# Per-half weight splitting at start-up, an earlier si scaling on the Scalar engine, and the last batch's g1 low-part work moved from GpSimd to the Vector engine

A Trainium2 kernel in raw Bass, reviewed for correctness before it was run.

## The reference

~~~python
import numpy as np
import jax
import jax.numpy as jnp
def _softmax(x, axis=-1):
    return jax.nn.softmax(x, axis=axis)
def _gelu(x):
    return jax.nn.gelu(x, approximate=True)
def _silu(x):
    return jax.nn.silu(x)
def _sigmoid(x):
    return jax.nn.sigmoid(x)
def _layernorm(x, axis=-1, eps=1e-05):
    m = jnp.mean(x, axis=axis, keepdims=True)
    v = jnp.var(x, axis=axis, keepdims=True)
    return (x - m) / jnp.sqrt(v + eps)
def _scatter_add(tgt, idx, src, axis=0):
    return tgt.at[idx].add(src)
def _segment_sum(src, seg, n):
    return jax.ops.segment_sum(src, seg, n)
kernel_name = 'mk_adj_resnorm_d1_adj_r2_c54ca4'
def setup_inputs(seed: int=0):
    np.random.seed(seed)
    _w = jnp.asarray
    def _rec_inputs():
        import jax
        import jax.numpy as jnp
        _gk = jax.random.key(seed)
        x = -0.0002928 + 1 * jax.random.normal(jax.random.fold_in(_gk, 1), (16, 512, 256), jnp.float32)
        _w = (1.0 + jnp.arange(512, dtype=jnp.float32)) ** (-0.5)
        _w = _w / _w.mean()
        _pij = jnp.clip(0.0078125 * _w[:, None] * _w[None, :], 0.0, 1.0)
        _a = jax.random.uniform(jax.random.fold_in(_gk, 2), (16, 512, 512)) < _pij
        _a = jnp.logical_or(_a, jnp.swapaxes(_a, -1, -2))
        _a = jnp.logical_or(_a, jnp.eye(512, dtype=bool))
        _af = _a.astype(jnp.float32)
        _af = _af * jax.random.uniform(jax.random.fold_in(_gk, 3), (16, 512, 512), jnp.float32, 0.05, 1)
        adj = _af
        return (x, adj)
    x, adj = _rec_inputs()
    def _L0_gnn_setup():
        import jax, jax.numpy as jnp
        import numpy as np
        B, N, DIN, DOUT, K = (4, 1024, 256, 256, 3)
        key = jax.random.key(seed)
        ks = jax.random.split(key, 8)
        X = jax.random.normal(ks[0], (B, N, DIN), dtype=jnp.float32)
        A = jax.random.uniform(ks[1], (B, N, N), dtype=jnp.float32)
        Wv = jax.random.normal(ks[2], (DIN, DOUT), dtype=jnp.float32) * 0.02
        bv = jax.random.normal(ks[3], (DOUT,), dtype=jnp.float32) * 0.02
        aw = jax.random.normal(ks[4], (2 * DOUT, 1), dtype=jnp.float32) * 0.05
        ab = jax.random.normal(ks[5], (1,), dtype=jnp.float32) * 0.05
        Wk = jax.random.normal(ks[6], (K, DIN, DOUT), dtype=jnp.float32) * 0.02
        bk = jax.random.normal(ks[7], (K, DOUT), dtype=jnp.float32) * 0.02
        return {'X': X, 'A': A, 'Wv': Wv, 'bv': bv, 'aw': aw, 'ab': ab, 'Wk': Wk, 'bk': bk}
    _L0_gnn_all = _L0_gnn_setup()
    _L0_gnn_in = {k: v for k, v in _L0_gnn_all.items() if k in ('Wv', 'bv', 'aw', 'ab', 'Wk', 'bk')}
    del _L0_gnn_all
    return {'x': x, 'adj': adj, 'L0_gnn_Wv': _L0_gnn_in['Wv'], 'L0_gnn_bv': _L0_gnn_in['bv'], 'L0_gnn_aw': _L0_gnn_in['aw'], 'L0_gnn_ab': _L0_gnn_in['ab'], 'L0_gnn_Wk': _L0_gnn_in['Wk'], 'L0_gnn_bk': _L0_gnn_in['bk']}
def reference(x, adj, L0_gnn_Wv, L0_gnn_bv, L0_gnn_aw, L0_gnn_ab, L0_gnn_Wk, L0_gnn_bk):
    import jax
    import jax.numpy as jnp
    def _L0_gnn_ref(X, A, Wv, bv, aw, ab, Wk, bk):
        import jax, jax.numpy as jnp
        import numpy as np
        B, N, DIN, DOUT, K = (4, 1024, 256, 256, 3)
        d = Wv.shape[1]
        Xw = X @ Wv + bv
        sj = Xw @ aw[:d, 0]
        si = Xw @ aw[d:, 0]
        e = jax.nn.leaky_relu(sj[:, None, :] + si[:, :, None] + ab[0], negative_slope=0.2)
        alpha_matrix = A * jnp.exp(e)
        transition = alpha_matrix / (jnp.sum(alpha_matrix, axis=-1, keepdims=True) + 1e-12)
        H = jnp.zeros(X.shape[:-1] + (d,), dtype=X.dtype)
        Xk = X
        for k in range(Wk.shape[0]):
            H = H + Xk @ Wk[k] + bk[k]
            Xk = jnp.einsum('bij,bjd->bid', transition, Xk)
        return jax.nn.relu(H)
    x = _layernorm(x + _L0_gnn_ref(x, adj, L0_gnn_Wv, L0_gnn_bv, L0_gnn_aw, L0_gnn_ab, L0_gnn_Wk, L0_gnn_bk), axis=-1)
    return x
_drawn_inputs = setup_inputs
def setup_inputs(seed=0):
    import zlib
    import numpy as np
    out = dict(_drawn_inputs(seed))
    spreads = {}
    factors = {'L0_gnn_Wv': 3.424, 'L0_gnn_bv': 21.532, 'L0_gnn_aw': 3.482}
    for name, (base, spread) in spreads.items():
        noise = np.random.default_rng([zlib.crc32(name.encode()), seed]).standard_normal(out[name].shape)
        drawn = base * np.exp(spread * noise) if base else spread * noise
        out[name] = jnp.asarray(drawn.astype(out[name].dtype))
    for name, factor in factors.items():
        out[name] = (out[name] * factor).astype(out[name].dtype)
    return out
~~~

## The kernel before

This version passed the check below.

~~~python
from collections import namedtuple
from contextlib import ExitStack
from concourse import mybir
ALU = mybir.AluOpType
ACT = mybir.ActivationFunctionType
F32 = mybir.dt.float32
F32R = mybir.dt.float32r
P = 128
SLOPE = 0.2
SUM_EPS = 1e-12
VAR_EPS = 1e-5
Batch = namedtuple("Batch", "at pair slot")
def batch(number):
    return Batch(number, number // 2, number % 2)
FIRST = batch(0)
SECOND = batch(1)
def in_loop(i, ahead):
    return Batch(2 * i + ahead, i + ahead // 2, ahead % 2)
def after(engine, semaphore, count):
    if not isinstance(count, int) or count > 0:
        engine.wait_ge(semaphore, count)
def gnn_resnorm(nc, x, adj, Wv, bv, aw, ab, Wk, bk, out):
    B, N, D = x.shape
    HOPS = Wk.shape[0]
    NT = N // P
    DT = D // P
    WA = 2 * D
    WB = D + 4
    SJ, SJ_REST, SI = D, D + 1, D + 2
    LAST = batch(B - 1)
    assert N == 4 * P and D == 2 * P and HOPS == 3 and B % 2 == 0
    with ExitStack() as ctx:
        def sb(name, shape, dt=F32):
            return ctx.enter_context(nc.sbuf_tensor(name, shape, dt))
        def psum(name, shape):
            return ctx.enter_context(nc.psum_tensor(name, shape, F32))
        def sem(name):
            return ctx.enter_context(nc.semaphore(name))
        hop_ps = psum("hop_ps", [P, 2, 512])
        feat_ps = psum("feat_ps", [P, 2, 512])
        adj_ps = psum("adj_ps", [P, 2, 512])
        xt_ps = psum("xt_ps", [P, 2, 512])
        ident = sb("ident", [P, P])
        minus_half = sb("minus_half", [P, NT])
        minus_one = sb("minus_one", [P, NT])
        var_eps = sb("var_eps", [P, NT])
        w_raw = sb("w_raw", [P, DT, WA + WB])
        w_high = sb("w_high", [P, DT, WA + WB], F32R)
        w_low = sb("w_low", [P, DT, WA + WB], F32R)
        wv_sb = sb("wv_sb", [P, DT, D])
        aw_row = sb("aw_row", [P, 2, D])
        bv_row = sb("bv_row", [P, D])
        bk_row = sb("bk_row", [P, HOPS, D])
        ab_col = sb("ab_col", [P, 1])
        scratch = sb("scratch", [P, 6, D])
        bias_sum = sb("bias_sum", [P, D])
        dots = sb("dots", [P, 4])
        bias_row = sb("bias_row", [P, WB])
        x_in = sb("x_in", [P, 2, NT, D])
        x_res = sb("x_res", [P, 2, NT, D])
        a_in = sb("a_in", [P, 2, NT, N])
        xt_high = sb("xt_high", [P, DT, N], F32R)
        xt_low = sb("xt_low", [P, DT, N], F32R)
        xw0 = sb("xw0", [P, 2, NT, WB])
        xw1 = sb("xw1", [P, NT, D])
        g2_high = sb("g2_high", [P, NT, D + 2], F32R)
        g2_low = sb("g2_low", [P, NT, D], F32R)
        si_slope = sb("si_slope", [P, N])
        expo = sb("expo", [P, NT, N])
        alpha = sb("alpha", [P, NT, N])
        alpha_high = sb("alpha_high", [P, 2, NT, N], F32R)
        alpha_low = sb("alpha_low", [P, 2, NT, N], F32R)
        rowsum = sb("rowsum", [P, NT])
        inv_sum = sb("inv_sum", [P, NT])
        g1 = sb("g1", [P, NT, D])
        g1_high = sb("g1_high", [P, NT, D], F32R)
        g1_low = sb("g1_low", [P, NT, D], F32R)
        h = sb("h", [P, 2, D])
        y = sb("y", [P, 2, NT, D])
        stats = sb("stats", [P, NT, 6])
        moments = sb("moments", [P, 2, NT, 2])
        neg_mean = sb("neg_mean", [P, NT])
        variance = sb("variance", [P, NT])
        inv_std = sb("inv_std", [P, 2, NT])
        shift = sb("shift", [P, 2, NT])
        ident_zeroed = sem("ident_zeroed")
        ident_made = sem("ident_made")
        ones_made = sem("ones_made")
        wv_loaded = sem("wv_loaded")
        wk_loaded = sem("wk_loaded")
        w0_loaded = sem("w0_loaded")
        rows_loaded = sem("rows_loaded")
        dots_made = sem("dots_made")
        w_folded = sem("w_folded")
        w_high_made = sem("w_high_made")
        w_split = sem("w_split")
        x_loaded = [sem(f"x_loaded{s}") for s in range(2)]
        a_loaded = [sem(f"a_loaded{s}") for s in range(2)]
        stored = [sem(f"stored{s}") for s in range(2)]
        xt_turned = sem("xt_turned")
        featB_done = sem("featB_done")
        featA_done = sem("featA_done")
        si_spread = sem("si_spread")
        adj_turned = sem("adj_turned")
        hop1_done = sem("hop1_done")
        hop2_done = sem("hop2_done")
        xt_high_made = sem("xt_high_made")
        g2_high_made = sem("g2_high_made")
        si_sloped = sem("si_sloped")
        expo_done = sem("expo_done")
        alpha_high_made = sem("alpha_high_made")
        g1_high_made = sem("g1_high_made")
        normalised = sem("normalised")
        xt_split = sem("xt_split")
        feat_out = [sem(f"feat_out{s}") for s in range(2)]
        hop_out = [sem(f"hop_out{s}") for s in range(2)]
        alpha_made = [sem(f"alpha_made{s}") for s in range(2)]
        scores_made = sem("scores_made")
        rowsum_made = sem("rowsum_made")
        inv_sum_made = sem("inv_sum_made")
        y_made = sem("y_made")
        stats_made = sem("stats_made")
        moments_made = sem("moments_made")
        variance_made = sem("variance_made")
        inv_std_made = sem("inv_std_made")
        shift_made = sem("shift_made")
        res_kept = sem("res_kept")
        alpha_split = sem("alpha_split")
        g1_split = sem("g1_split")
        x_d = x.rearrange("b (t p) d -> b p t d", p=P)
        a_d = adj.rearrange("b (t p) j -> b p t j", p=P)
        out_d = out.rearrange("b (t p) d -> b p t d", p=P)
        wk_d = Wk.rearrange("k (t p) e -> k p t e", p=P)
        wv_d = Wv.rearrange("(t p) e -> p t e", p=P)
        def si_rows(n):
            return hop_ps[:, 1, :] if n is FIRST else xt_ps[:, 0, :]
        block = ctx.enter_context(nc.Block())
        @block.sync
        def _(sp):
            def load_x(n):
                sp.dma_start(x_in[:, n.slot], x_d[n.at]).then_inc(x_loaded[n.slot], 16)
            def load_a(n):
                sp.dma_start(a_in[:, n.slot], a_d[n.at]).then_inc(a_loaded[n.slot], 16)
            def replace(n):
                m = Batch(n.at + 2, n.pair + 1, n.slot)
                sp.wait_ge(adj_turned, NT * (n.at + 1))
                load_a(m)
                sp.wait_ge(xt_turned, DT * (n.at + 1))
                sp.wait_ge(res_kept, n.at + 1)
                load_x(m)
            def store(b):
                sp.wait_ge(normalised, NT * (b.at + 1))
                sp.dma_start(out_d[b.at], y[:, b.slot]).then_inc(stored[b.slot], 16)
            load_x(batch(0))
            for c, k in enumerate((2, 1)):
                sp.dma_start(w_raw[:, :, c * D:(c + 1) * D], wk_d[k]).then_inc(wk_loaded, 16)
            sp.dma_start(wv_sb[:, :, :], wv_d).then_inc(wv_loaded, 16)
            sp.dma_start(w_raw[:, :, WA:WA + D], wk_d[0]).then_inc(w0_loaded, 16)
            load_a(batch(0))
            load_x(batch(1))
            load_a(batch(1))
            replace(batch(0))
            replace(batch(1))
            with sp.Fori(1, B // 2 - 1) as i:
                for ahead in range(2):
                    replace(in_loop(i, ahead))
                    store(in_loop(i, ahead - 2))
            for b in range(B - 4, B - 1):
                store(batch(b))
            for done, tiles in ((NT - 1, slice(0, NT - 1)), (NT, slice(NT - 1, NT))):
                sp.wait_ge(normalised, NT * LAST.at + done)
                sp.dma_start(out_d[LAST.at][:, tiles], y[:, LAST.slot, tiles]).then_inc(stored[LAST.slot], 16)
            sp.wait_ge(stored[0], 16 * (B // 2))
            sp.wait_ge(stored[1], 16 * (B // 2 + 1))
        @block.tensor
        def _(pe):
            def turn_x(m, dt):
                if dt == 0:
                    pe.wait_ge(x_loaded[m.slot], 16 * (m.pair + 1))
                    if m is not SECOND:
                        after(pe, scores_made, NT * m.at)
                else:
                    after(pe, xt_split, DT * m.at)
                for t in range(NT):
                    mm = pe.transpose(xt_ps[:, dt, t * P:(t + 1) * P],
                                      x_in[:, m.slot, t, dt * P:(dt + 1) * P], ident[:, :])
                mm.then_inc(xt_turned, 1)
            def split_product(ps, c0, c1, n, t, fresh):
                for dt in range(DT):
                    if fresh and t == 0:
                        pe.wait_ge(xt_split, DT * n.at + dt + 1)
                    xh = xt_high[:, dt, t * P:(t + 1) * P]
                    xl = xt_low[:, dt, t * P:(t + 1) * P]
                    pe.matmul(ps, xh, w_high[:, dt, c0:c1], start=(dt == 0), stop=False)
                    pe.matmul(ps, xh, w_low[:, dt, c0:c1], start=False, stop=False)
                    mm = pe.matmul(ps, xl, w_high[:, dt, c0:c1], start=False, stop=(dt == DT - 1))
                return mm
            def features_b(n, t):
                pe.wait_ge(feat_out[t % 2], 4 * n.at + (2 if n is FIRST else 0) + t // 2)
                split_product(feat_ps[:, t % 2, 0:WB], WA, WA + WB, n, t, n is not FIRST).then_inc(featB_done, 1)
            def features_a(n, t):
                after(pe, feat_out[t % 2], 4 * n.at + (0 if n is FIRST else 2) + t // 2)
                split_product(feat_ps[:, t % 2, 0:WA], 0, WA, n, t, n is FIRST).then_inc(featA_done, 1)
            def spread_si(n):
                done = 4 if n is FIRST else 4 * n.at + 2
                pe.wait_ge(feat_out[0], done)
                pe.wait_ge(feat_out[1], done)
                for t in range(NT):
                    mm = pe.transpose(si_rows(n)[:, t * P:(t + 1) * P],
                                      xw0[:, n.slot, t, SI:SI + 1].to_broadcast([P, P]), ident[:, :])
                mm.then_inc(si_spread, 1)
            def turn_adj(n, j):
                if j == 0:
                    pe.wait_ge(a_loaded[n.slot], 16 * (n.pair + 1))
                after(pe, alpha_made[j % 2], 2 * n.at + j // 2)
                for t in range(NT):
                    mm = pe.transpose(adj_ps[:, j % 2, t * P:(t + 1) * P],
                                      a_in[:, n.slot, t, j * P:(j + 1) * P], ident[:, :])
                mm.then_inc(adj_turned, 1)
            def hop1(b, t):
                if t == 0:
                    pe.wait_ge(feat_out[0], 4 * (b.at + 1))
                    pe.wait_ge(feat_out[1], 4 * (b.at + 1))
                after(pe, hop_out[t % 2], 4 * b.at + t // 2)
                ps = hop_ps[:, t % 2, :]
                for j in range(NT):
                    if t == 0:
                        pe.wait_ge(alpha_split, NT * b.at + j + 1)
                    ah = alpha_high[:, b.slot, j, t * P:(t + 1) * P]
                    al = alpha_low[:, b.slot, j, t * P:(t + 1) * P]
                    pe.matmul(ps[:, 0:D + 2], ah, g2_high[:, j, :], start=(j == 0), stop=False)
                    pe.matmul(ps[:, 0:D], ah, g2_low[:, j, :], start=False, stop=False)
                    mm = pe.matmul(ps[:, 0:D + 2], al, g2_high[:, j, :], start=False, stop=(j == NT - 1))
                mm.then_inc(hop1_done, 1)
            def hop2(b, t):
                pe.wait_ge(hop_out[t % 2], 4 * b.at + 2 + t // 2)
                ps = hop_ps[:, t % 2, 0:D]
                for j in range(NT):
                    if t == 0:
                        pe.wait_ge(g1_split, NT * b.at + j + 1)
                    ah = alpha_high[:, b.slot, j, t * P:(t + 1) * P]
                    al = alpha_low[:, b.slot, j, t * P:(t + 1) * P]
                    pe.matmul(ps, ah, g1_high[:, j, :], start=(j == 0), stop=False)
                    pe.matmul(ps, ah, g1_low[:, j, :], start=False, stop=False)
                    mm = pe.matmul(ps, al, g1_high[:, j, :], start=False, stop=(j == NT - 1))
                mm.then_inc(hop2_done, 1)
            def iteration(b, n=None, m=None):
                hop1(b, 0)
                hop1(b, 1)
                if n:
                    spread_si(n)
                hop1(b, 2)
                hop1(b, 3)
                if n:
                    for t in range(NT - 1):
                        features_a(n, t)
                        turn_adj(n, t)
                    features_a(n, NT - 1)
                if m:
                    turn_x(m, 0)
                    turn_x(m, 1)
                if n:
                    turn_adj(n, NT - 1)
                for t in range(NT):
                    hop2(b, t)
                    if m:
                        features_b(m, t)
            pe.wait_ge(ident_made, 1)
            turn_x(FIRST, 0)
            turn_x(FIRST, 1)
            pe.wait_ge(w_split, 1)
            for t in range(NT):
                features_a(FIRST, t)
            pe.wait_ge(w_split, 2)
            for t in range(NT):
                features_b(FIRST, t)
            spread_si(FIRST)
            turn_x(SECOND, 0)
            turn_x(SECOND, 1)
            turn_adj(FIRST, 0)
            turn_adj(FIRST, 1)
            features_b(SECOND, 0)
            features_b(SECOND, 1)
            turn_adj(FIRST, 2)
            features_b(SECOND, 2)
            turn_adj(FIRST, 3)
            features_b(SECOND, 3)
            pe.wait_ge(ones_made, 1)
            iteration(batch(0), batch(1), batch(2))
            iteration(batch(1), batch(2), batch(3))
            with pe.Fori(1, B // 2 - 1) as i:
                for ahead in range(2):
                    iteration(in_loop(i, ahead), in_loop(i, ahead + 1), in_loop(i, ahead + 2))
            iteration(batch(B - 2), batch(B - 1))
            iteration(LAST)
        @block.scalar
        def _(act):
            def high_x(m, dt):
                act.wait_ge(xt_turned, DT * m.at + dt + 1)
                act.copy(xt_high[:, dt, :], xt_ps[:, dt, :]).then_inc(xt_high_made, 1)
            def high_g2(n, t):
                act.wait_ge(featA_done, NT * n.at + t + 1)
                act.copy(g2_high[:, t, 0:D], feat_ps[:, t % 2, 0:D])
                act.copy(xw1[:, t, :], feat_ps[:, t % 2, D:2 * D]).then_inc(g2_high_made, 1)
            def slope_si(n):
                act.wait_ge(si_spread, n.at + 1)
                act.mul(si_slope[:, :], si_rows(n), SLOPE).then_inc(si_sloped, 1)
            def exponential(n, j):
                act.wait_ge(scores_made, NT * n.at + j + 1)
                act.activation(expo[:, j, :], expo[:, j, :], ACT.Exp,
                               bias=xw0[:, n.slot, j, SJ:SJ + 1]).then_inc(expo_done, 1)
            def high_alpha(n, j):
                act.wait_ge(alpha_made[j % 2], 2 * n.at + j // 2 + 1)
                act.copy(alpha_high[:, n.slot, j, :], alpha[:, j, :]).then_inc(alpha_high_made, 1)
            def high_g1(b, t):
                if t == 0:
                    after(act, hop2_done, NT * b.at)
                act.wait_ge(hop_out[t % 2], 4 * b.at + t // 2 + 1)
                act.copy(g1_high[:, t, :], g1[:, t, :]).then_inc(g1_high_made, 1)
            def normalise(b, part=0, tiles=range(NT)):
                act.wait_ge(shift_made, b.at + part + 1)
                for t in tiles:
                    act.activation(y[:, b.slot, t, :], y[:, b.slot, t, :], ACT.Identity,
                                   bias=shift[:, b.slot, t:t + 1],
                                   scale=inv_std[:, b.slot, t:t + 1]).then_inc(normalised, 1)
            def keep_residual(n):
                act.wait_ge(x_loaded[n.slot], 16 * (n.pair + 1))
                after(act, y_made, NT * (n.at - 1))
                act.copy(x_res[:, n.slot], x_in[:, n.slot]).then_inc(res_kept, 1)
            def iteration(b, n=None, m=None, last=None):
                high_g1(b, 0)
                high_g1(b, 1)
                if n:
                    slope_si(n)
                    exponential(n, 0)
                high_g1(b, 2)
                if n:
                    exponential(n, 1)
                high_g1(b, 3)
                if n:
                    high_g2(n, 0)
                    exponential(n, 2)
                    high_g2(n, 1)
                    exponential(n, 3)
                    high_alpha(n, 0)
                    high_g2(n, 2)
                    high_alpha(n, 1)
                    high_g2(n, 3)
                if m:
                    high_x(m, 0)
                    high_x(m, 1)
                if n:
                    high_alpha(n, NT - 2)
                    high_alpha(n, NT - 1)
                    keep_residual(n)
                if last:
                    normalise(last)
            act.dma_start(aw_row[:, :, :].rearrange("p m e -> p (m e)"),
                          aw.rearrange("e o -> (o e)").partition_broadcast(P)).then_inc(rows_loaded, 16)
            act.dma_start(bv_row[:, :], bv.partition_broadcast(P)).then_inc(rows_loaded, 16)
            act.dma_start(ab_col[:, :], ab.partition_broadcast(P)).then_inc(rows_loaded, 16)
            act.dma_start(bk_row[:, :, :].rearrange("p k e -> p (k e)"),
                          bk.rearrange("k e -> (k e)").partition_broadcast(P)).then_inc(rows_loaded, 16)
            act.preload_act_table(ACT.Exp)
            high_x(FIRST, 0)
            high_x(FIRST, 1)
            act.wait_ge(wk_loaded, 2 * 16)
            act.copy(w_high[:, :, 0:WA], w_raw[:, :, 0:WA]).then_inc(w_high_made, 1)
            act.wait_ge(w_folded, 1)
            act.copy(w_high[:, :, WA:], w_raw[:, :, WA:]).then_inc(w_high_made, 1)
            for t in range(NT):
                high_g2(FIRST, t)
            keep_residual(FIRST)
            slope_si(FIRST)
            high_x(SECOND, 0)
            high_x(SECOND, 1)
            exponential(FIRST, 0)
            exponential(FIRST, 1)
            high_alpha(FIRST, 0)
            exponential(FIRST, 2)
            high_alpha(FIRST, 1)
            exponential(FIRST, 3)
            high_alpha(FIRST, 2)
            high_alpha(FIRST, 3)
            iteration(batch(0), batch(1), batch(2))
            iteration(batch(1), batch(2), batch(3), batch(0))
            with act.Fori(1, B // 2 - 1) as i:
                for ahead in range(2):
                    iteration(in_loop(i, ahead), in_loop(i, ahead + 1), in_loop(i, ahead + 2),
                              in_loop(i, ahead - 1))
            iteration(batch(B - 2), batch(B - 1), None, batch(B - 3))
            iteration(LAST, None, None, batch(B - 2))
            normalise(LAST, 0, range(NT - 1))
            normalise(LAST, 1, [NT - 1])
        @block.vector
        def _(dve):
            def low_x(m, dt):
                dve.wait_ge(xt_high_made, DT * m.at + dt + 1)
                dve.tensor_tensor(xt_low[:, dt, :], xt_ps[:, dt, :], xt_high[:, dt, :].bitcast(F32),
                                  ALU.subtract).then_inc(xt_split, 1)
            def keep_xw0(n, t):
                dve.wait_ge(featB_done, NT * n.at + t + 1)
                dve.tensor_tensor(xw0[:, n.slot, t, :], feat_ps[:, t % 2, 0:WB], bias_row[:, :],
                                  ALU.add).then_inc(feat_out[t % 2], 1)
            def low_g2(n, t):
                dve.wait_ge(g2_high_made, NT * n.at + t + 1)
                dve.tensor_tensor(g2_low[:, t, :], feat_ps[:, t % 2, 0:D], g2_high[:, t, 0:D].bitcast(F32),
                                  ALU.subtract).then_inc(feat_out[t % 2], 1)
            def score(n, j):
                if j == 0:
                    dve.wait_ge(si_sloped, n.at + 1)
                    after(dve, alpha_made[0], 2 * n.at)
                    after(dve, alpha_made[1], 2 * n.at)
                dve.scalar_tensor_tensor(out=expo[:, j, :], in0=si_slope[:, :],
                                         scalar=xw0[:, n.slot, j, SJ_REST:SJ_REST + 1],
                                         in1=si_rows(n), op0=ALU.add,
                                         op1=ALU.max).then_inc(scores_made, 1)
            def make_alpha(n, j):
                if j == 0:
                    after(dve, alpha_split, NT * n.at)
                dve.wait_ge(adj_turned, NT * n.at + j + 1)
                dve.wait_ge(expo_done, NT * n.at + j + 1)
                dve.tensor_tensor(alpha[:, j, :], adj_ps[:, j % 2, :], expo[:, j, :],
                                  ALU.mult).then_inc(alpha_made[j % 2], 1)
            def leave_hop1(b, t):
                if t == 0:
                    after(dve, g1_split, NT * b.at)
                dve.wait_ge(hop1_done, NT * b.at + t + 1)
                dve.tensor_scalar(rowsum[:, t:t + 1], hop_ps[:, t % 2, D:D + 1], SUM_EPS, None,
                                  ALU.add).then_inc(rowsum_made, 1)
                dve.wait_ge(rowsum_made, NT * b.at + t + 1)
                dve.reciprocal(inv_sum[:, t:t + 1], rowsum[:, t:t + 1]).then_inc(inv_sum_made, 1)
                dve.wait_ge(inv_sum_made, NT * b.at + t + 1)
                dve.scalar_tensor_tensor(out=g1[:, t, :], in0=hop_ps[:, t % 2, 0:D],
                                         scalar=inv_sum[:, t:t + 1], in1=xw1[:, t, :],
                                         op0=ALU.mult, op1=ALU.add).then_inc(hop_out[t % 2], 1)
            def leave_hop2(b, t):
                dve.wait_ge(hop2_done, NT * b.at + t + 1)
                dve.scalar_tensor_tensor(out=h[:, t % 2, :], in0=hop_ps[:, t % 2, 0:D],
                                         scalar=inv_sum[:, t:t + 1], in1=xw0[:, b.slot, t, 0:D],
                                         op0=ALU.mult, op1=ALU.add).then_inc(hop_out[t % 2], 1)
            def add_residual(b, t):
                if t == 0:
                    after(dve, stored[b.slot], 16 * b.pair)
                    dve.wait_ge(res_kept, b.at + 1)
                dve.wait_ge(hop_out[t % 2], 4 * b.at + 2 + t // 2 + 1)
                dve.scalar_tensor_tensor(out=y[:, b.slot, t, :], in0=h[:, t % 2, :], scalar=0.0,
                                         in1=x_res[:, b.slot, t, :], op0=ALU.max,
                                         op1=ALU.add).then_inc(y_made, 1)
                dve.wait_ge(y_made, NT * b.at + t + 1)
                dve.bn_stats(stats[:, t, :], y[:, b.slot, t, :]).then_inc(stats_made, 1)
            def gather_moments(b, tiles=range(NT)):
                for t in tiles:
                    last = dve.bn_aggr(moments[:, b.slot, t, :], stats[:, t, :])
                last.then_inc(moments_made, 1)
            def iteration(b, n=None, m=None):
                leave_hop1(b, 0)
                leave_hop1(b, 1)
                if n:
                    score(n, 0)
                leave_hop1(b, 2)
                if n:
                    score(n, 1)
                leave_hop1(b, 3)
                if n:
                    score(n, 2)
                    low_g2(n, 0)
                    score(n, 3)
                    make_alpha(n, 0)
                    low_g2(n, 1)
                    make_alpha(n, 1)
                    low_g2(n, 2)
                    make_alpha(n, 2)
                    low_g2(n, 3)
                if m:
                    low_x(m, 0)
                    low_x(m, 1)
                if n:
                    make_alpha(n, NT - 1)
                for t in range(NT):
                    leave_hop2(b, t)
                    add_residual(b, t)
                    if t == NT - 1:
                        dve.wait_ge(stats_made, NT * (b.at + 1))
                    if m:
                        keep_xw0(m, t)
                    if b is LAST and t == NT - 2:
                        dve.wait_ge(stats_made, NT * b.at + NT - 1)
                        gather_moments(b, range(NT - 1))
                gather_moments(b, [NT - 1] if b is LAST else range(NT))
            dve.memset(bias_row[:, SI:WB], 0.0)
            dve.memset(w_raw[:, :, WA + SI + 1:WA + WB], 0.0)
            low_x(FIRST, 0)
            low_x(FIRST, 1)
            dve.wait_ge(w_high_made, 1)
            dve.tensor_tensor(w_low[:, :, 0:WA], w_raw[:, :, 0:WA], w_high[:, :, 0:WA].bitcast(F32),
                              ALU.subtract).then_inc(w_split, 1)
            dve.wait_ge(wv_loaded, 16)
            dve.wait_ge(rows_loaded, 4 * 16)
            for half, column in enumerate((WA + SJ, WA + SI)):
                for dt in range(DT):
                    dve.tensor_tensor_reduce(scratch[:, 3 * half + dt, :], wv_sb[:, dt, :], aw_row[:, half, :],
                                             1.0, 0.0, ALU.mult, ALU.add,
                                             w_raw[:, dt, column:column + 1]).then_inc(dots_made, 1)
                dve.tensor_tensor_reduce(scratch[:, 3 * half + 2, :], bv_row[:, :], aw_row[:, half, :],
                                         1.0, 0.0, ALU.mult, ALU.add,
                                         dots[:, half:half + 1]).then_inc(dots_made, 1)
            dve.tensor_tensor(bias_sum[:, :], bk_row[:, 0, :], bk_row[:, 1, :], ALU.add).then_inc(dots_made, 1)
            dve.wait_ge(dots_made, 6)
            dve.tensor_scalar(w_raw[:, :, WA + SJ_REST], w_raw[:, :, WA + SJ], SLOPE - 1.0, None, ALU.mult)
            dve.tensor_tensor(dots[:, 2:3], dots[:, 0:1], dots[:, 1:2], ALU.add).then_inc(dots_made, 1)
            dve.wait_ge(w0_loaded, 16)
            dve.wait_ge(dots_made, 8)
            dve.tensor_tensor(bias_row[:, SJ:SJ + 1], dots[:, 2:3], ab_col[:, :], ALU.add).then_inc(w_folded, 1)
            dve.tensor_tensor(bias_row[:, 0:D], bias_sum[:, :], bk_row[:, 2, :], ALU.add)
            dve.wait_ge(w_folded, 1)
            dve.tensor_scalar(bias_row[:, SJ_REST:SJ_REST + 1], bias_row[:, SJ:SJ + 1], SLOPE - 1.0, None,
                              ALU.mult).then_inc(w_folded, 1)
            dve.wait_ge(w_high_made, 2)
            dve.tensor_tensor(w_low[:, :, WA:], w_raw[:, :, WA:], w_high[:, :, WA:].bitcast(F32),
                              ALU.subtract).then_inc(w_split, 1)
            for t in range(NT):
                low_g2(FIRST, t)
            dve.wait_ge(w_folded, 2)
            for t in range(NT):
                keep_xw0(FIRST, t)
            score(FIRST, 0)
            low_x(SECOND, 0)
            score(FIRST, 1)
            low_x(SECOND, 1)
            make_alpha(FIRST, 0)
            keep_xw0(SECOND, 0)
            score(FIRST, 2)
            make_alpha(FIRST, 1)
            keep_xw0(SECOND, 1)
            score(FIRST, 3)
            make_alpha(FIRST, 2)
            keep_xw0(SECOND, 2)
            make_alpha(FIRST, 3)
            keep_xw0(SECOND, 3)
            iteration(batch(0), batch(1), batch(2))
            iteration(batch(1), batch(2), batch(3))
            with dve.Fori(1, B // 2 - 1) as i:
                for ahead in range(2):
                    iteration(in_loop(i, ahead), in_loop(i, ahead + 1), in_loop(i, ahead + 2))
            iteration(batch(B - 2), batch(B - 1))
            iteration(LAST)
        @block.gpsimd
        def _(pool):
            def low_g1(b, t):
                pool.wait_ge(g1_high_made, NT * b.at + t + 1)
                pool.tensor_tensor(g1_low[:, t, :], g1[:, t, :], g1_high[:, t, :].bitcast(F32),
                                   ALU.subtract).then_inc(g1_split, 1)
            def low_alpha(n, j):
                pool.wait_ge(alpha_high_made, NT * n.at + j + 1)
                pool.tensor_tensor(alpha_low[:, n.slot, j, :], alpha[:, j, :],
                                   alpha_high[:, n.slot, j, :].bitcast(F32),
                                   ALU.subtract).then_inc(alpha_split, 1)
            def norm_factors(b, part=0, tiles=slice(0, NT)):
                pool.wait_ge(moments_made, b.at + part + 1)
                pool.tensor_tensor(neg_mean[:, tiles], moments[:, b.slot, tiles, 0], minus_one[:, tiles], ALU.mult)
                pool.tensor_tensor(variance[:, tiles], moments[:, b.slot, tiles, 1], var_eps[:, tiles],
                                   ALU.add).then_inc(variance_made, 1)
                pool.wait_ge(variance_made, b.at + part + 1)
                pool.tensor_tensor(inv_std[:, b.slot, tiles], variance[:, tiles], minus_half[:, tiles],
                                   ALU.pow).then_inc(inv_std_made, 1)
                pool.wait_ge(inv_std_made, b.at + part + 1)
                pool.tensor_tensor(shift[:, b.slot, tiles], neg_mean[:, tiles], inv_std[:, b.slot, tiles],
                                   ALU.mult).then_inc(shift_made, 1)
            def iteration(b, n=None):
                for t in range(NT):
                    low_g1(b, t)
                if n:
                    for j in range(NT):
                        low_alpha(n, j)
                if b is LAST:
                    norm_factors(b, 0, slice(0, NT - 1))
                    norm_factors(b, 1, slice(NT - 1, NT))
                else:
                    norm_factors(b)
            pool.memset(minus_half[:, :], -0.5)
            pool.memset(minus_one[:, :], -1.0)
            pool.memset(var_eps[:, :], VAR_EPS)
            pool.memset(ident[:, :], 0.0).then_inc(ident_zeroed, 1)
            pool.wait_ge(ident_zeroed, 1)
            pool.affine_select(out=ident[:, :], in_=ident[:, :], compare_op=ALU.not_equal, fill=1.0,
                               base=0, pattern=[[-1, P]], channel_multiplier=1).then_inc(ident_made, 1)
            pool.memset(g2_high[:, :, D:D + 2].bitcast(F32), 1.0).then_inc(ones_made, 1)
            n = batch(0)
            for j in range(NT):
                low_alpha(n, j)
            iteration(batch(0), batch(1))
            iteration(batch(1), batch(2))
            with pool.Fori(1, B // 2 - 1) as i:
                for ahead in range(2):
                    iteration(in_loop(i, ahead), in_loop(i, ahead + 1))
            iteration(batch(B - 2), batch(B - 1))
            iteration(LAST)
_INS = ["x", "adj", "L0_gnn_Wv", "L0_gnn_bv", "L0_gnn_aw", "L0_gnn_ab", "L0_gnn_Wk", "L0_gnn_bk"]
def kernel(**inputs):
    import numpy as _np
    import concourse.bacc as _bacc
    from concourse import mybir as _mybir
    from concourse.bass_utils import run_bass_kernel_spmd as _run
    nc = _bacc.Bacc("TRN2", target_bir_lowering=False, num_devices=1)
    arrays, args = {}, []
    for name in _INS:
        a = _np.ascontiguousarray(inputs[name])
        arrays[f"in_{name}_dram"] = a
        args.append(nc.dram_tensor(f"in_{name}_dram", a.shape, _mybir.dt.from_np(a.dtype), kind="ExternalInput").ap())
    shape = arrays["in_x_dram"].shape
    args.append(nc.dram_tensor("out_0_dram", shape, _mybir.dt.float32, kind="ExternalOutput").ap())
    gnn_resnorm(nc, *args)
    r = _run(nc, [arrays], core_ids=[0])
    return r.results[0]["out_0_dram"]
~~~

## The change

The change shortens the head and tail of the pipelined GNN kernel. The hop weights are rounded and split one 128-row half at a time, so the first feature matmuls can start once half 0 is ready. `slope_si` is issued right after the first `high_g1`, so scoring of the next batch can begin sooner. For the last batch the Vector engine, idle there, computes the low parts of g1 in place of the slower GpSimd.

~~~diff
--- before.py
+++ after.py
@@ -188,8 +188,10 @@
             def split_product(ps, c0, c1, n, t, fresh):
                 for dt in range(DT):
                     if fresh and t == 0:
                         pe.wait_ge(xt_split, DT * n.at + dt + 1)
+                        if n is FIRST:
+                            pe.wait_ge(w_split, dt + 1)
                     xh = xt_high[:, dt, t * P:(t + 1) * P]
                     xl = xt_low[:, dt, t * P:(t + 1) * P]
                     pe.matmul(ps, xh, w_high[:, dt, c0:c1], start=(dt == 0), stop=False)
                     pe.matmul(ps, xh, w_low[:, dt, c0:c1], start=False, stop=False)
@@ -267,12 +269,11 @@
                         features_b(m, t)
             pe.wait_ge(ident_made, 1)
             turn_x(FIRST, 0)
             turn_x(FIRST, 1)
-            pe.wait_ge(w_split, 1)
             for t in range(NT):
                 features_a(FIRST, t)
-            pe.wait_ge(w_split, 2)
+            pe.wait_ge(w_split, DT + 1)
             for t in range(NT):
                 features_b(FIRST, t)
             spread_si(FIRST)
             turn_x(SECOND, 0)
@@ -328,11 +329,12 @@
                 after(act, y_made, NT * (n.at - 1))
                 act.copy(x_res[:, n.slot], x_in[:, n.slot]).then_inc(res_kept, 1)
             def iteration(b, n=None, m=None, last=None):
                 high_g1(b, 0)
+                if n:
+                    slope_si(n)
                 high_g1(b, 1)
                 if n:
-                    slope_si(n)
                     exponential(n, 0)
                 high_g1(b, 2)
                 if n:
                     exponential(n, 1)
@@ -364,9 +366,10 @@
             act.preload_act_table(ACT.Exp)
             high_x(FIRST, 0)
             high_x(FIRST, 1)
             act.wait_ge(wk_loaded, 2 * 16)
-            act.copy(w_high[:, :, 0:WA], w_raw[:, :, 0:WA]).then_inc(w_high_made, 1)
+            for dt in range(DT):
+                act.copy(w_high[:, dt, 0:WA], w_raw[:, dt, 0:WA]).then_inc(w_high_made, 1)
             act.wait_ge(w_folded, 1)
             act.copy(w_high[:, :, WA:], w_raw[:, :, WA:]).then_inc(w_high_made, 1)
             for t in range(NT):
                 high_g2(FIRST, t)
@@ -433,8 +436,12 @@
                 dve.wait_ge(inv_sum_made, NT * b.at + t + 1)
                 dve.scalar_tensor_tensor(out=g1[:, t, :], in0=hop_ps[:, t % 2, 0:D],
                                          scalar=inv_sum[:, t:t + 1], in1=xw1[:, t, :],
                                          op0=ALU.mult, op1=ALU.add).then_inc(hop_out[t % 2], 1)
+            def low_g1(b, t):
+                dve.wait_ge(g1_high_made, NT * b.at + t + 1)
+                dve.tensor_tensor(g1_low[:, t, :], g1[:, t, :], g1_high[:, t, :].bitcast(F32),
+                                  ALU.subtract).then_inc(g1_split, 1)
             def leave_hop2(b, t):
                 dve.wait_ge(hop2_done, NT * b.at + t + 1)
                 dve.scalar_tensor_tensor(out=h[:, t % 2, :], in0=hop_ps[:, t % 2, 0:D],
                                          scalar=inv_sum[:, t:t + 1], in1=xw0[:, b.slot, t, 0:D],
@@ -457,12 +464,19 @@
                 leave_hop1(b, 0)
                 leave_hop1(b, 1)
                 if n:
                     score(n, 0)
+                if b is LAST:
+                    low_g1(b, 0)
                 leave_hop1(b, 2)
                 if n:
                     score(n, 1)
+                if b is LAST:
+                    low_g1(b, 1)
                 leave_hop1(b, 3)
+                if b is LAST:
+                    low_g1(b, 2)
+                    low_g1(b, 3)
                 if n:
                     score(n, 2)
                     low_g2(n, 0)
                     score(n, 3)
@@ -491,11 +505,12 @@
             dve.memset(bias_row[:, SI:WB], 0.0)
             dve.memset(w_raw[:, :, WA + SI + 1:WA + WB], 0.0)
             low_x(FIRST, 0)
             low_x(FIRST, 1)
-            dve.wait_ge(w_high_made, 1)
-            dve.tensor_tensor(w_low[:, :, 0:WA], w_raw[:, :, 0:WA], w_high[:, :, 0:WA].bitcast(F32),
-                              ALU.subtract).then_inc(w_split, 1)
+            for dt in range(DT):
+                dve.wait_ge(w_high_made, dt + 1)
+                dve.tensor_tensor(w_low[:, dt, 0:WA], w_raw[:, dt, 0:WA], w_high[:, dt, 0:WA].bitcast(F32),
+                                  ALU.subtract).then_inc(w_split, 1)
             dve.wait_ge(wv_loaded, 16)
             dve.wait_ge(rows_loaded, 4 * 16)
             for half, column in enumerate((WA + SJ, WA + SI)):
                 for dt in range(DT):
@@ -515,9 +530,9 @@
             dve.tensor_tensor(bias_row[:, 0:D], bias_sum[:, :], bk_row[:, 2, :], ALU.add)
             dve.wait_ge(w_folded, 1)
             dve.tensor_scalar(bias_row[:, SJ_REST:SJ_REST + 1], bias_row[:, SJ:SJ + 1], SLOPE - 1.0, None,
                               ALU.mult).then_inc(w_folded, 1)
-            dve.wait_ge(w_high_made, 2)
+            dve.wait_ge(w_high_made, DT + 1)
             dve.tensor_tensor(w_low[:, :, WA:], w_raw[:, :, WA:], w_high[:, :, WA:].bitcast(F32),
                               ALU.subtract).then_inc(w_split, 1)
             for t in range(NT):
                 low_g2(FIRST, t)
@@ -567,10 +582,11 @@
                 pool.wait_ge(inv_std_made, b.at + part + 1)
                 pool.tensor_tensor(shift[:, b.slot, tiles], neg_mean[:, tiles], inv_std[:, b.slot, tiles],
                                    ALU.mult).then_inc(shift_made, 1)
             def iteration(b, n=None):
-                for t in range(NT):
-                    low_g1(b, t)
+                if b is not LAST:
+                    for t in range(NT):
+                        low_g1(b, t)
                 if n:
                     for j in range(NT):
                         low_alpha(n, j)
                 if b is LAST:
~~~

## The check

The check is the build for the chip, then a run in the instruction-level simulator with its race detector on. The run must end, and the outputs must be finite and agree with the reference within bounds. The ways it can end:

A. it passes
B. a data race: two accesses to the same memory (SBUF, PSUM or DRAM) that nothing orders, a PSUM bank conflict among them
C. a semaphore race: a wait that different increments can meet, or an increment or clear that is not ordered with a wait and can change what the wait sees
D. deadlock or hang: instructions wait on each other for ever, whether the build finds the cycle, the simulator stops, or the run times out
E. NaN or inf turns up in an output or on the way
F. wrong values: finite, but they differ from the reference by more than the check allows
G. a read of memory that was never written or still holds another tile's data, or an access out of bounds
H. the build refuses the kernel: no space, an operand or instruction that the hardware rules do not allow, or a check of the builder such as low-precision accumulation
I. the chip stops the program with an error

## The review, before the run

**Weight split.** ACT now increments `w_high_made` DT = 2 times for the A columns and once for B. DVE waits for 1, 2 and then `DT + 1` = 3.
- DVE increments `w_split` three times. PE waits for 1 and 2 inside `split_product`, and for 3 before `features_b(FIRST, t)`.
- The in-loop wait is reached only from `features_a(FIRST, 0)`, because `features_b(FIRST)` passes `fresh` as False.
- The dt slices of `w_high` and `w_low` are disjoint. Safe.

**`slope_si` moved up.** It needs `si_spread`, which PE raises after `hop1(b, 0)`, `hop1(b, 1)` and the `feat_out` waits. None of these needs `high_g1(b, 1)`, so no cycle arises.
- Overwriting `si_slope` is ordered after the old scores, because ACT waited for every `scores_made` of the preceding batch in `exponential`.
- `xt_ps` bank 0 is read by ACT and then by DVE, with `si_sloped` between them. `turn_x(m, 0)` waits for all scores. Safe.

**`low_g1` on DVE, B = 16, LAST.at = 15.**
- DVE waits for `g1_high_made` 61 to 64. Each needs `leave_hop1` of the same tile, which is already issued, and the first also needs `hop2_done` 60, for which DVE has already waited in `leave_hop2(14, 3)`, so there is no deadlock.
- `g1_low` was last read by `hop2(14)`. DVE waited for `hop2_done` 60 in `leave_hop2(14, 3)`.
- The last GpSimd write of `g1_low` and the 60th `g1_split` increment precede DVE's wait `after(dve, g1_split, NT * b.at)`. The two incrementing engines are therefore ordered, and PE's waits for 61 to 64 have one meaning.
- The arithmetic, dtypes and `bitcast(F32)` match `low_g2`. Numerics are unchanged.

**What GpSimd loses.** Removing `low_g1` from its last iteration also removes a wait and an increment that carried order.
- `inv_std` and `shift`, slot 1: ACT's `normalise(13)` precedes `high_g1(15, 0)`, which DVE awaits before raising `moments_made`. Still ordered.
- `moments`, slot 1: the read in `norm_factors(13)` precedes `low_g1(14)`, covered by `g1_split` 60. Still ordered.
- `variance`: GpSimd itself waited for `inv_std_made` 15 after the last read. Still ordered.
- `neg_mean` has one buffer and no slot. `norm_factors(14)` ends with the `shift` instruction, which reads `neg_mean[:, tiles]`. GpSimd never waits for its `shift_made`.
- The next GpSimd instruction is now the write of `neg_mean[:, 0:3]` in `norm_factors(LAST, 0)`, behind only `pool.wait_ge(moments_made, 16)`.

**Does that wait cover the read?** Before the change it did. `low_g1(15)` came later in GpSimd's queue, its `g1_split` led to `hop2`, then `hop2_done`, then DVE, then `moments_made`.
- Now DVE's history at `gather_moments(LAST, range(3))` holds `alpha_split` 64 (before `norm_factors(14)`), `g1_high_made` 64 (before ACT's `normalise(14)`), and `stored[1]` 112 (the store of batch 13).
- None of these includes `shift_made` 15. Only program order on one engine separates the read from the write.

The Trainium skill's GPSIMD Engine Reference says that completion gates whoever waits on the semaphore and does not hold back the next Pool instruction. Both accesses use the same partitions, so each core meets them in order and the values should be right. A detector that demands a completion edge would still report a write after an unordered read.

The kernel behaves as if such edges matter: DVE waits on its own `alpha_made` before rewriting `expo`, and `scratch` has six separate slots for throwaway outputs. Whether the detector exempts write-after-read on one engine is not shown by the code.

The least trusted place is `neg_mean` between `norm_factors(batch(14))` and `norm_factors(LAST, 0)`. A wait on `shift_made`, or a slot dimension, would close it.

Shapes, space and initialisation are otherwise unchanged.

Chances: A 43%, B 49%, C 2%, D 2%, E 0.5%, F 1.5%, G 0.5%, H 1%, I 0.5%.

Forecast: B

## The result

The version failed with a data race.

~~~text
RaceCondition: Single-core race (core 0)
WRITE(neg_mean) without proper synchronization with prior op READ(neg_mean) which is Pool instruction #195, but this WRITE is only synchronized with Pool instructions through #194.
Prior Instruction I-2718 :  PL TensorTensor wait:S[inv_std_made]>=15 out=[dt.float32@shift_set:[[8, 128], [1, 4]]] in=[dt.float32@neg_mean_set:[[4, 128], [1, 4]], dt.float32@inv_std_set:[[8, 128], [1, 4]]] op=AluOpType.mult  update:S[shift_made]++1
Current Instruction I-2720 :  PL TensorTensor wait:S[moments_made]>=16 out=[dt.float32@neg_mean_set:[[4, 128], [1, 3]]] in=[dt.float32@moments_set+8:[[16, 128], [2, 3]], dt.float32@minus_one_set:[[4, 128], [1, 3]]] op=AluOpType.mult 
~~~

## The repair

A later version passed the same check. Against the failing version:

~~~diff
--- before.py
+++ after.py
@@ -79,8 +79,8 @@
         y = sb("y", [P, 2, NT, D])
         stats = sb("stats", [P, NT, 6])
         moments = sb("moments", [P, 2, NT, 2])
-        neg_mean = sb("neg_mean", [P, NT])
-        variance = sb("variance", [P, NT])
+        neg_mean = sb("neg_mean", [P, 2, NT])
+        variance = sb("variance", [P, 2, NT])
         inv_std = sb("inv_std", [P, 2, NT])
         shift = sb("shift", [P, 2, NT])
         ident_zeroed = sem("ident_zeroed")
@@ -573,14 +573,14 @@
                                    ALU.subtract).then_inc(alpha_split, 1)
             def norm_factors(b, part=0, tiles=slice(0, NT)):
                 pool.wait_ge(moments_made, b.at + part + 1)
-                pool.tensor_tensor(neg_mean[:, tiles], moments[:, b.slot, tiles, 0], minus_one[:, tiles], ALU.mult)
-                pool.tensor_tensor(variance[:, tiles], moments[:, b.slot, tiles, 1], var_eps[:, tiles],
+                pool.tensor_tensor(neg_mean[:, b.slot, tiles], moments[:, b.slot, tiles, 0], minus_one[:, tiles], ALU.mult)
+                pool.tensor_tensor(variance[:, b.slot, tiles], moments[:, b.slot, tiles, 1], var_eps[:, tiles],
                                    ALU.add).then_inc(variance_made, 1)
                 pool.wait_ge(variance_made, b.at + part + 1)
-                pool.tensor_tensor(inv_std[:, b.slot, tiles], variance[:, tiles], minus_half[:, tiles],
+                pool.tensor_tensor(inv_std[:, b.slot, tiles], variance[:, b.slot, tiles], minus_half[:, tiles],
                                    ALU.pow).then_inc(inv_std_made, 1)
                 pool.wait_ge(inv_std_made, b.at + part + 1)
-                pool.tensor_tensor(shift[:, b.slot, tiles], neg_mean[:, tiles], inv_std[:, b.slot, tiles],
+                pool.tensor_tensor(shift[:, b.slot, tiles], neg_mean[:, b.slot, tiles], inv_std[:, b.slot, tiles],
                                    ALU.mult).then_inc(shift_made, 1)
             def iteration(b, n=None):
                 if b is not LAST:
~~~

## Which parts matter

Each of these was run through the same check:

- only the part of the repair at lines 82 to 83 (from `neg_mean = sb("neg_mean", [P, NT])`) of the failing version: was refused by the build ("IndexError: slice (Some(0), Some(4), None) for dimension 1 is out of range [0, 2] for [128, 2, 4] /   line 563, in gnn_resnorm: @block.gpsimd /   line 608, in _: iteration(batch(0), batch(1))")
- only the part of the repair at lines 576 to 583 (from `pool.tensor_tensor(neg_mean[:, tiles], moments[:, b.slot, tiles, 0], m`) of the failing version: was refused by the build ("IndexError: too many indices for AP: access pattern is 2-dimensional, but 3 were indexed /   line 563, in gnn_resnorm: @block.gpsimd /   line 608, in _: iteration(batch(0), batch(1))")

## Why

The fault is in the GpSimd `iteration`, where the change wraps `low_g1` in `if b is not LAST:`. That removes more than arithmetic from the last batch. Those four instructions carried the only ordering edge over `neg_mean` between `norm_factors(14)` and `norm_factors(LAST, 0)`.

The tool's operands fix the trip.
- The prior instruction waits for `inv_std_made` 15. The code waits for `b.at + part + 1`, so this is batch 14, part 0. Its output starts at offset 0 of `shift`, which is slot 0. It is the last line of `norm_factors`, and it reads all four columns of `neg_mean`.
- The current instruction waits for `moments_made` 16, so it is batch 15, part 0. Its input is at `moments_set+8`, which is slot 1 (NT * 2 = 8 elements). It writes columns 0 to 2 of `neg_mean`, which the prior instruction reads.

`neg_mean` is declared `[P, NT]`, with no slot, so both calls use the same bytes.

In the version before, GpSimd's queue held `norm_factors(14)`, then `low_g1(15, 0..3)`, then `norm_factors(LAST, 0)`. The `low_g1` increments of `g1_split` came after the read of `neg_mean`. PE's `hop2` waited on them, DVE waited for `hop2_done`, and DVE then raised `moments_made`. The wait for `moments_made` 16 thus reached back past that read.

After the change no GpSimd compute instruction lies between the two calls. The low parts come from DVE, so the chain through `g1_split` says nothing new about GpSimd. `low_alpha(15)` stands before `norm_factors(14)` in GpSimd's code, so `alpha_split` does not cover the read either. ACT does wait for `shift_made` 15, in `normalise(14)`, but that stands after `high_g1(15, 3)`. In the last batch DVE waits for ACT through `g1_high_made` and through `res_kept` 16, which ACT raises earlier still, in `keep_residual` of batch 15 before `high_g1(15, 0)`. It waits for `stored[1]` only to 16 * 7 = 112, the store of batch 13.

What GpSimd does know is its own wait for `inv_std_made` 15, which covers the `pow`, the instruction just before the read in code. This fits "only synchronized with Pool instructions through #194" against a read at #195.

Earlier batches keep the edge, because `low_g1` still runs on GpSimd for every batch up to 14.

The repair gives `neg_mean` a slot dimension and indexes it by `b.slot`. Batch 14 then reads slot 0 and batch 15 writes slot 1. Slot 1 was last read in `norm_factors(13)`. That read is ordered: its `shift_made` 14 is awaited by ACT in `normalise(13)`, which precedes `high_g1(15, 0)`; DVE waits for that in `low_g1(15, 0)`, before it raises `moments_made` 16. The two accesses no longer share bytes, so this is a cure and not a silencing of the check.

By the code, the slot for `variance` does not answer this message. `variance` is read by the `pow`, and GpSimd already waits for `inv_std_made` 15 before it reaches batch 15. A slot on `neg_mean` alone was not run. Nor was the other short repair, a GpSimd wait for `shift_made` before `neg_mean` is rewritten.

The part runs do not separate the two buffers. Each hunk alone was refused by the build, one for a slice out of range and one for too many indices. They show only that declarations and uses must change together.

The rest of the change stands unaltered in the passing version: the weight split by halves, the earlier `slope_si` and the DVE `low_g1`. None of it needed repair.

## On a chip

Probably only the checker objects. The Trainium skill's GPSIMD Engine Reference says that each core serves its own 16 partitions and starts the next Pool instruction once it has finished its share of the last; the stale reads it reports concern partitions that a different core wrote, and here read and write touch the same partitions. This is inferred from that page and the code; no run on a chip is shown.

## The review in hindsight

The review was right in both the letter and the place. The deciding step was to treat the moved work as a lost edge: "Removing `low_g1` from its last iteration also removes a wait and an increment that carried order." It then went through each buffer of `norm_factors`, cleared `inv_std`, `shift`, `moments` and `variance` by naming what orders each, and was left with `neg_mean`. It rebuilt the old path through `g1_split` and showed that DVE's waits reaching `alpha_split` 64, `g1_high_made` 64 and `stored[1]` 112 do not include `shift_made` 15. It did not name `res_kept` 16, which does not include it either. Both remedies it named fit the evidence; the slot dimension is the one that ran.

The one weak step was "Whether the detector exempts write-after-read on one engine is not shown by the code", which left 43% on a pass. The review had already cited evidence against an exemption, though not proof. In `score`, DVE waits for its own `alpha_made` before rewriting `expo`, which DVE itself read in `make_alpha`. That wait guards a write after a read on one engine.

## What to carry to other kernels

When work moves from one engine to another, list what its waits and increments ordered besides its own data: later waits may have covered earlier instructions of the old engine only through that work's increment. Then check every single-buffered scratch tile on the old engine for a rewrite after a read, because the race detector here did not accept program order on one engine as ordering. Check the last trip apart from the loop, since an `if b is LAST` branch can drop an edge that every other trip keeps.
